# A change to a kernel

A Trainium2 kernel in raw Bass. Each change is traced through the code before it is run; then its result is given, and at the end why.

## The inputs

From the reference program:

~~~python
kernel_name = 'mk_conv_seq_d1_conv_nchw256_r4_8aa79f'
~~~

The reference program's inputs, by name, type and shape:

~~~text
x: float32 [16, 64, 16, 16]
L0_conv_norm1_g: float32 [64]
L0_conv_norm1_b: float32 [64]
L0_conv_in_w: float32 [192, 64]
L0_conv_in_b: float32 [192]
L0_conv_out_w: float32 [64, 64]
L0_conv_out_b: float32 [64]
L0_conv_proj_w: float32 [64, 64]
L0_conv_proj_b: float32 [64]
L0_conv_norm2_g: float32 [64]
L0_conv_norm2_b: float32 [64]
L0_conv_fc1_w: float32 [256, 64]
L0_conv_fc1_b: float32 [256]
L0_conv_fc2_w: float32 [64, 256]
L0_conv_fc2_b: float32 [64]
~~~

## The kernel

This version passes the check below.

~~~python
from contextlib import ExitStack
import numpy as np
import concourse.bass as bass
from concourse import mybir
F32 = mybir.dt.float32
F32R = mybir.dt.float32r
ALU = mybir.AluOpType
ACT = mybir.ActivationFunctionType
AX = mybir.AxisListType
B, C, HH, WW = 16, 64, 16, 16
WIN, SHIFT = 8, 4
HEADS = 8
D = C // HEADS
HIDDEN = 4 * C
EPS = 1e-6
P = 128
TOK = HH * WW
TILES = B // 2
L = WIN * WIN
PAIRS = TOK // L
BLK = TOK // P
GRP = BLK * 2
M2 = HIDDEN // P
STEP = 2 * TOK
STEPS = TILES // 2
ALL = TILES * TOK
MASK_SPLIT = 5
NV = 12
G1, B1, BQ, BV, OUTB, PROJB, G2, B2, FC2B, FC1B = 0, 1, 2, 4, 5, 6, 7, 8, 9, 10
NM = 12
EARLY = P + NM + NV + 3 * C
LATE = HIDDEN + M2 * C + 3 * P
def swin_block_kernel(nc, x_tok_d, x_ch_d, early_d, late_d, out_d):
    ctx = ExitStack()
    with ctx:
        def sb(name, shape, dtype=F32):
            return ctx.enter_context(nc.sbuf_tensor(name, shape, dtype))
        def bank(name):
            return ctx.enter_context(nc.psum_tensor(name, [P, 512], F32))
        def sem(name):
            return ctx.enter_context(nc.semaphore(name))
        x_tok = sb("x_tok", [P, ALL])
        x_ch = sb("x_ch", [P, ALL])
        early = sb("early", [P, EARLY])
        late = sb("late", [P, LATE])
        ident = early[:, 0:P]
        half_mask = early[:, P:P + 2]
        head_mask = early[:, P + 2:P + 2 + HEADS]
        row_mask = early[:, P + 10:P + 12]
        vec = early[:, P + NM:P + NM + NV]
        w_in_t = early[:, P + NM + NV:EARLY]
        w_fc1_t = late[:, 0:HIDDEN]
        w_fc2_t = late[:, HIDDEN:HIDDEN + M2 * C]
        w_v_x = late[0:C, LATE - 3 * P:LATE - 2 * P]
        out_w_x = late[0:C, LATE - 2 * P:LATE - P]
        proj_w_t = late[0:C, LATE - P:LATE]
        w_qk = sb("w_qk", [P, 2, P])
        w_v = sb("w_v", [P, P])
        b_qk = sb("b_qk", [P, 3])
        b_v = sb("b_v", [P, 1])
        w_out = sb("w_out", [P, 2, C])
        b_out = sb("b_out", [P, 1])
        w_fc1 = sb("w_fc1", [P, HIDDEN])
        w_fc1_r = sb("w_fc1_r", [P, 2, HIDDEN], F32R)
        b_fc1 = sb("b_fc1", [P, M2])
        zeros = sb("zeros", [P, P])
        stats1 = sb("stats1", [P, 2, GRP, 6])
        mv1 = sb("mv1", [P, 2, GRP, 2])
        var1 = sb("var1", [P, 2, GRP])
        rstd1 = sb("rstd1", [P, 2, GRP])
        stats2 = sb("stats2", [P, 2, GRP, 6])
        mv2 = sb("mv2", [P, 2, GRP, 2])
        var2 = sb("var2", [P, 2, GRP])
        rstd2 = sb("rstd2", [P, 2, GRP])
        minus_half = sb("minus_half", [P, GRP])
        xhat = sb("xhat", [P, 2, TOK])
        zhat = sb("zhat", [P, 2, TOK])
        xn = sb("xn", [P, 2, TOK])
        q_bd = sb("q_bd", [P, 2, PAIRS, P])
        k_ch = sb("k_ch", [P, 2, TOK])
        k_mask = sb("k_mask", [P, 2, PAIRS, HEADS, L])
        v_z = sb("v_z", [P, 2, PAIRS, P])
        row_max = sb("row_max", [P, 2, HEADS], F32R)
        minus_ident = sb("minus_ident", [P, P], F32R)
        probs = sb("probs", [P, 2, 512])
        probs_t = sb("probs_t", [P, 2, 512])
        row_sum = sb("row_sum", [P, 2, PAIRS, HEADS])
        recip = sb("recip", [P, PAIRS * HEADS])
        recip_x = sb("recip_x", [P, PAIRS * HEADS, 2 * D])
        recip_t = sb("recip_t", [P, 512])
        attn = sb("attn", [P, PAIRS, 2, L])
        y_all = sb("y_all", [P, ALL])
        z_all = sb("z_all", [P, 2, ALL], F32R)
        hidden = sb("hidden", [P, 2, 4, STEP])
        result = sb("result", [P, 2, STEP])
        ps_s = [bank("ps_s0"), bank("ps_s1")]
        ps_pt = bank("ps_pt")
        ps_u = [bank("ps_u0"), bank("ps_u1")]
        ps_m0, ps_m1, ps_m2 = bank("ps_m0"), bank("ps_m1"), bank("ps_m2")
        ps_h = [ps_s[0], ps_s[1], ps_pt, ps_m0]
        ps_f = ps_u
        s_early, s_late = sem("s_early"), sem("s_late")
        s_xtok, s_xch = [sem(f"s_xtok{i}") for i in range(4)], sem("s_xch")
        s_zeros = sem("s_zeros")
        s_ident, s_kmask0, s_centred1, s_centred2 = (
            sem("s_ident"), sem("s_kmask0"), sem("s_centred1"), sem("s_centred2"))
        s_zero, s_wqkv, s_bps, s_bias, s_lps, s_latew = (
            sem("s_zero"), sem("s_wqkv"), sem("s_bps"), sem("s_bias"), sem("s_lps"), sem("s_latew"))
        s_st1, s_mv1, s_var1, s_rstd1, s_xhat, s_x1, s_xn = (
            sem("s_st1"), sem("s_mv1"), sem("s_var1"), sem("s_rstd1"), sem("s_xhat"), sem("s_x1"), sem("s_xn"))
        s_qk, s_qkch, s_kmask, s_v, s_vz = (
            sem("s_qk"), sem("s_qkch"), sem("s_kmask"), sem("s_v"), sem("s_vz"))
        s_scores, s_max, s_shifted, s_exp, s_sum, s_pt, s_ptsb, s_pv = (
            sem("s_scores"), sem("s_max"), sem("s_shifted"), sem("s_exp"), sem("s_sum"), sem("s_pt"),
            sem("s_ptsb"), sem("s_pv"))
        s_recip, s_recx, s_r, s_rsb, s_attn, s_proj, s_y, s_yt = (
            sem("s_recip"), sem("s_recx"), sem("s_r"), sem("s_rsb"), sem("s_attn"), sem("s_proj"),
            sem("s_y"), sem("s_yt"))
        s_st2, s_mv2, s_var2, s_rstd2, s_zhat, s_zt, s_z, s_zlow = (
            sem("s_st2"), sem("s_mv2"), sem("s_var2"), sem("s_rstd2"), sem("s_zhat"), sem("s_zt"), sem("s_z"),
            sem("s_zlow"))
        s_fc1, s_gelu, s_fc2, s_res = sem("s_fc1"), sem("s_gelu"), sem("s_fc2"), sem("s_res")
        s_out = [sem(f"s_out{s}") for s in range(STEPS)]
        XTOK = [(0, 1), (1, 2), (2, 4), (4, 8)]
        def xtok_load(k):
            return next(i for i, (a, b) in enumerate(XTOK) if a <= k < b)
        def tile_ok(k):
            return 0 <= k < TILES
        block = ctx.enter_context(nc.Block())
        @block.sync
        def _(sp):
            for i, (a, b) in enumerate(XTOK):
                if i == 2:
                    sp.dma_start(late[:], late_d).then_inc(s_late, 16)
                sp.dma_start(x_tok[:, a * TOK:b * TOK], x_tok_d[:, a * TOK:b * TOK]).then_inc(s_xtok[i], 16)
            sp.dma_start(x_ch[:], x_ch_d).then_inc(s_xch, 16)
            for s in range(STEPS):
                sp.wait_ge(s_res, s + 1)
                sp.dma_start(out_d[:, s * STEP:(s + 1) * STEP], result[:, s % 2, :]).then_inc(s_out[s], 16)
            for s in range(STEPS):
                sp.wait_ge(s_out[s], 16)
        @block.tensor
        def _(pe):
            def scores(k, b, p):
                if k == 0 and p % 2 == 0:
                    pe.wait_ge(s_kmask, p // 2 + 1)
                    pe.wait_ge(s_kmask0, p // 2 + 1)
                if k >= 1 and p == 0:
                    pe.wait_ge(s_kmask, k + 2)
                if p == 0:
                    pe.wait_ge(s_qkch, 3 * k + 3)
                if k * PAIRS + p >= 2:
                    pe.wait_ge(s_exp, k * PAIRS + p - 1)
                nc.tensor.matmul(ps_s[p % 2][:], q_bd[:, b, p, :],
                                 k_mask[:, b, p].rearrange("q h j -> q (h j)"),
                                 start=True, stop=True).then_inc(s_scores, 1)
            def shift_scores(k, b, p):
                if k * PAIRS + p == 0:
                    pe.wait_ge(s_ident, 1)
                pe.wait_ge(s_max, k * PAIRS + p + 1)
                nc.tensor.matmul(ps_s[p % 2][:], minus_ident[:],
                                 row_max[:, p % 2, :].unsqueeze(2).to_broadcast([P, HEADS, L]),
                                 start=False, stop=True, skip_group_check=True).then_inc(s_shifted, 1)
            def transpose_probs(k, b, p):
                pe.wait_ge(s_exp, k * PAIRS + p + 1)
                if k * PAIRS + p >= 1:
                    pe.wait_ge(s_ptsb, k * PAIRS + p)
                for hp in range(4):
                    ins = nc.tensor.transpose(ps_pt[:, hp * P:(hp + 1) * P],
                                              probs[:, p % 2, hp * P:(hp + 1) * P], ident)
                ins.then_inc(s_pt, 1)
            def weigh_values(k, b, p):
                pe.wait_ge(s_ptsb, k * PAIRS + p + 1)
                if p == 0:
                    pe.wait_ge(s_vz, 4 * k + 4)
                    if k >= 2:
                        pe.wait_ge(s_attn, k - 1)
                for hp in range(4):
                    ins = nc.tensor.matmul(ps_u[b][32 * hp:32 * hp + 32, p * P:(p + 1) * P],
                                           v_z[:, b, p, 32 * hp:32 * hp + 32],
                                           probs_t[:, p % 2, hp * P:(hp + 1) * P],
                                           start=True, stop=True, tile_position=(0, 32 * hp))
                ins.then_inc(s_pv, 1)
            def x_transpose(k, b):
                pe.wait_ge(s_xhat, k + 1)
                if k >= 1:
                    pe.wait_ge(s_vz, 4 * k)
                for n in range(BLK):
                    ins = nc.tensor.transpose(ps_m0[:, n * P:(n + 1) * P],
                                              xhat[:, b, n * P:(n + 1) * P], ident)
                ins.then_inc(s_x1, 1)
            def project_qk(k, b):
                pe.wait_ge(s_xn, k + 1)
                for i in range(2):
                    ins = nc.tensor.matmul(ps_m0[:, i * TOK:(i + 1) * TOK], w_qk[:, i, :], xn[:, b, :],
                                           start=True, stop=True)
                ins.then_inc(s_qk, 1)
            def project_v(k, b):
                pe.wait_ge(s_qkch, 3 * k + 3)
                for n in range(BLK):
                    ins = nc.tensor.matmul(ps_m0[:, n * P:(n + 1) * P], xn[:, b, n * P:(n + 1) * P], w_v[:],
                                           start=True, stop=True)
                ins.then_inc(s_v, 1)
            def recip_transpose(k, b):
                pe.wait_ge(s_recx, k + 1)
                if k >= 2:
                    pe.wait_ge(s_zlow, 2 * k - 2)
                for p in range(PAIRS):
                    ins = nc.tensor.transpose(
                        ps_m1[:, p * P:(p + 1) * P],
                        recip_x[:, p * HEADS:(p + 1) * HEADS, :].rearrange("q h e -> q (h e)"), ident)
                ins.then_inc(s_r, 1)
            def project_out(k, b):
                pe.wait_ge(s_attn, k + 1)
                if k == 0:
                    pe.wait_ge(s_latew, 3)
                if k >= 1:
                    pe.wait_ge(s_centred2, k)
                for w in range(2):
                    ins = nc.tensor.matmul(ps_m2[C * w:C * w + C, 0:TOK], w_out[:, w, :], attn[:, :, w, :],
                                           start=True, stop=True)
                ins.then_inc(s_proj, 1)
            def y_transpose(k, b):
                pe.wait_ge(s_y, k + 1)
                for n in range(BLK):
                    ins = nc.tensor.transpose(ps_m2[:, n * P:(n + 1) * P],
                                              y_all[:, k * TOK + n * P:k * TOK + (n + 1) * P], ident)
                ins.then_inc(s_yt, 1)
            def z_transpose(k, b):
                pe.wait_ge(s_zhat, k + 1)
                pe.wait_ge(s_rsb, k + 1 + tile_ok(k + 1))
                for n in range(BLK):
                    ins = nc.tensor.transpose(ps_m1[:, n * P:(n + 1) * P],
                                              zhat[:, b, n * P:(n + 1) * P], ident)
                ins.then_inc(s_zt, 1)
            def fc1(s):
                pe.wait_ge(s_zlow, 4 * s + 4)
                if s == 0:
                    pe.wait_ge(s_latew, 8)
                for n in range(4):
                    w, m = n // M2, n % M2
                    if s >= 1:
                        pe.wait_ge(s_gelu, 4 * (s - 1) + n + 1)
                    for part in range(2):
                        ins = nc.tensor.matmul(ps_h[n][:], w_fc1_r[:, part, m * P:(m + 1) * P],
                                               z_all[:, w, s * STEP:(s + 1) * STEP],
                                               start=(part == 0), stop=(part == 1))
                    ins.then_inc(s_fc1, 1)
            def fc2(s):
                if s >= 2:
                    pe.wait_ge(s_res, s - 1)
                for m in range(M2):
                    for w in range(2):
                        n = w * M2 + m
                        pe.wait_ge(s_gelu, 4 * s + n + 1)
                        ins = nc.tensor.matmul(ps_f[s % 2][C * w:C * w + C, :], w_fc2_t[:, m * C:(m + 1) * C],
                                               hidden[:, s % 2, n, :], start=(m == 0), stop=(m == M2 - 1))
                ins.then_inc(s_fc2, 1)
            def tile(t, b):
                last = t == TILES - 1
                for p in range(PAIRS):
                    nk, nb, np_ = (t, b, p + 1) if p + 1 < PAIRS else (t + 1, 1 - b, 0)
                    more = not (last and p == PAIRS - 1)
                    if more:
                        scores(nk, nb, np_)
                    transpose_probs(t, b, p)
                    if p >= 1:
                        weigh_values(t, b, p - 1)
                    elif tile_ok(t - 1):
                        weigh_values(t - 1, 1 - b, PAIRS - 1)
                    if p == 0:
                        if tile_ok(t + 1):
                            project_qk(t + 1, 1 - b)
                        if tile_ok(t - 2):
                            y_transpose(t - 2, b)
                    if p == 1 and tile_ok(t - 1):
                        recip_transpose(t - 1, 1 - b)
                    if p == 2 and tile_ok(t + 1):
                        project_v(t + 1, 1 - b)
                    if p == 3:
                        if tile_ok(t - 1):
                            project_out(t - 1, 1 - b)
                        if tile_ok(t + 2):
                            x_transpose(t + 2, b)
                        if tile_ok(t - 2):
                            z_transpose(t - 2, b)
                    if more:
                        shift_scores(nk, nb, np_)
            def warm_up(columns):
                for _ in range(columns // P):
                    nc.tensor.matmul(ps_pt[:, 0:P], zeros[:], zeros[:], start=True, stop=True)
            pe.wait_ge(s_zeros, 1)
            warm_up(6 * P)
            pe.wait_ge(s_early, 16)
            for i in range(2):
                for w in range(2):
                    ins = nc.tensor.matmul(ps_u[1][C * w:C * w + C, i:i + 1], w_in_t[0:C, i * C:(i + 1) * C],
                                           vec[0:C, B1:B1 + 1], start=True, stop=True)
            ins.then_inc(s_bps, 1)
            warm_up(4 * P)
            x_transpose(0, 0)
            warm_up(2 * P)
            pe.wait_ge(s_wqkv, 4)
            project_qk(0, 0)
            pe.wait_ge(s_late, 16)
            pe.wait_ge(s_bias, 2)
            nc.tensor.matmul(ps_u[1][:, 0:C], out_w_x, proj_w_t[:, 0:C], start=True, stop=True)
            nc.tensor.matmul(ps_u[1][:, C:C + 1], proj_w_t, vec[0:C, OUTB:OUTB + 1],
                             start=True, stop=True)
            for m in range(M2):
                nc.tensor.matmul(ps_u[1][:, C + 1 + m:C + 2 + m], w_fc1_t[0:C, m * P:(m + 1) * P],
                                 vec[0:C, B2:B2 + 1], start=True, stop=True)
            nc.tensor.matmul(ps_u[1][:, C + 3:C + 4], w_v_x, vec[0:C, B1:B1 + 1],
                             start=True, stop=True).then_inc(s_lps, 1)
            warm_up(4 * P)
            project_v(0, 0)
            scores(0, 0, 0)
            x_transpose(1, 1)
            shift_scores(0, 0, 0)
            pe.wait_ge(s_latew, 6)
            for w in range(2):
                ins = nc.tensor.matmul(ps_u[1][C * w:C * w + C, C + 4:C + 5], w_out[:, w, :], b_v[:],
                                       start=True, stop=True)
            ins.then_inc(s_lps, 1)
            for t in range(TILES):
                tile(t, t % 2)
            weigh_values(TILES - 1, 1, PAIRS - 1)
            y_transpose(TILES - 2, 0)
            fc1(0)
            recip_transpose(TILES - 1, 1)
            fc1(1)
            project_out(TILES - 1, 1)
            z_transpose(TILES - 2, 0)
            y_transpose(TILES - 1, 1)
            fc2(0)
            fc1(2)
            fc2(1)
            z_transpose(TILES - 1, 1)
            fc1(3)
            fc2(2)
            fc2(3)
        @block.vector
        def _(dve):
            def bn_stats(k, b, groups, src, stats_b, s_st):
                for n in groups:
                    nc.vector.bn_stats(stats_b[:, b, n, :], src[:, n * C:(n + 1) * C]).then_inc(s_st, 1)
            def bn_aggr(k, b, stats_b, mv_b, s_st, s_mv):
                dve.wait_ge(s_st, GRP * k + GRP)
                for n in range(GRP):
                    ins = nc.vector.bn_aggr(mv_b[:, b, n, :], stats_b[:, b, n, :])
                ins.then_inc(s_mv, 1)
            def groups(ap):
                return ap.rearrange("q (n c) -> q n c", n=GRP)
            def centre(k, b, dst, src, mv_b, s_mv, s_done):
                dve.wait_ge(s_mv, k + 1)
                nc.vector.tensor_tensor(groups(dst[:, b, :]), groups(src),
                                        mv_b[:, b, :, 0:1].to_broadcast([P, GRP, C]),
                                        op=ALU.subtract).then_inc(s_done, 1)
            def scale(k, b, dst, rstd_b, s_centred, s_rstd, s_done):
                dve.wait_ge(s_centred, k + 1)
                dve.wait_ge(s_rstd, k + 1)
                nc.vector.tensor_tensor(groups(dst[:, b, :]), groups(dst[:, b, :]),
                                        rstd_b[:, b, :].unsqueeze(2).to_broadcast([P, GRP, C]),
                                        op=ALU.mult).then_inc(s_done, 1)
            def x_of(k):
                return x_tok[:, k * TOK:(k + 1) * TOK]
            def ln1_stats(k, b):
                dve.wait_ge(s_xtok[xtok_load(k)], 16)
                bn_stats(k, b, range(GRP), x_of(k), stats1, s_st1)
            def ln1_aggr(k, b):
                if k >= 2:
                    dve.wait_ge(s_rstd1, k - 1)
                bn_aggr(k, b, stats1, mv1, s_st1, s_mv1)
            def ln1_centre(k, b):
                if k >= 2:
                    dve.wait_ge(s_x1, k - 1)
                centre(k, b, xhat, x_of(k), mv1, s_mv1, s_centred1)
            def ln1_scale(k, b):
                scale(k, b, xhat, rstd1, s_centred1, s_rstd1, s_xhat)
            def ln2_stats(k, b):
                dve.wait_ge(s_yt, k + 1)
                bn_stats(k, b, range(GRP), ps_m2[:, 0:TOK], stats2, s_st2)
                bn_aggr(k, b, stats2, mv2, s_st2, s_mv2)
            def ln2_centre(k, b):
                if k >= 2:
                    dve.wait_ge(s_zt, k - 1)
                centre(k, b, zhat, ps_m2[:, 0:TOK], mv2, s_mv2, s_centred2)
            def ln2_scale(k, b):
                scale(k, b, zhat, rstd2, s_centred2, s_rstd2, s_zhat)
            def z_low(k, b):
                for w in range(2):
                    dve.wait_ge(s_z, 2 * k + w + 1)
                    nc.vector.tensor_tensor(z_all[C:P, w, k * TOK:(k + 1) * TOK], ps_m1[w * C:(w + 1) * C, 0:TOK],
                                            z_all[0:C, w, k * TOK:(k + 1) * TOK],
                                            op=ALU.subtract).then_inc(s_zlow, 1)
            def find_max(k, b, p):
                dve.wait_ge(s_scores, k * PAIRS + p + 1)
                if k * PAIRS + p >= 2:
                    dve.wait_ge(s_shifted, k * PAIRS + p - 1)
                nc.vector.tensor_reduce(row_max[:, p % 2, :], ps_s[p % 2][:].rearrange("q (h j) -> q h j", h=HEADS),
                                        axis=AX.X, op=ALU.max).then_inc(s_max, 1)
            def sum_rows(k, b, p):
                dve.wait_ge(s_exp, k * PAIRS + p + 1)
                nc.vector.tensor_reduce(row_sum[:, b, p, :],
                                        probs[:, p % 2, :].rearrange("q (h j) -> q h j", h=HEADS),
                                        axis=AX.X, op=ALU.add).then_inc(s_sum, 1)
            def reciprocal(k, b):
                dve.wait_ge(s_sum, PAIRS * k + PAIRS)
                if k >= 1:
                    dve.wait_ge(s_recx, k)
                nc.vector.reciprocal(recip[:], row_sum[:, b].rearrange("q p h -> q (p h)")).then_inc(s_recip, 1)
            def normalise_attn(k, b):
                dve.wait_ge(s_pv, PAIRS * k + PAIRS)
                dve.wait_ge(s_rsb, k + 1)
                if k >= 1:
                    dve.wait_ge(s_proj, k)
                nc.vector.tensor_tensor(attn[:].rearrange("q p w i -> q (p w i)"), ps_u[b][:], recip_t[:],
                                        op=ALU.mult).then_inc(s_attn, 1)
            def residual(k, b):
                dve.wait_ge(s_proj, k + 1)
                if k == 0:
                    dve.wait_ge(s_xch, 16)
                    dve.wait_ge(s_latew, 9)
                nc.vector.scalar_tensor_tensor(y_all[:, k * TOK:(k + 1) * TOK], ps_m2[:, 0:TOK], b_out[:, 0:1],
                                               x_ch[:, k * TOK:(k + 1) * TOK],
                                               op0=ALU.add, op1=ALU.add).then_inc(s_y, 1)
            def finish(s):
                dve.wait_ge(s_fc2, s + 1)
                dve.wait_ge(s_y, 2 * s + 2)
                if s >= 2:
                    dve.wait_ge(s_out[s - 2], 16)
                nc.vector.scalar_tensor_tensor(result[:, s % 2, :], ps_f[s % 2][:], vec[:, FC2B:FC2B + 1],
                                               y_all[:, s * STEP:(s + 1) * STEP],
                                               op0=ALU.add, op1=ALU.add).then_inc(s_res, 1)
            def tile(t, b):
                last = t == TILES - 1
                for p in range(PAIRS):
                    if p + 1 < PAIRS:
                        find_max(t, b, p + 1)
                    elif not last:
                        find_max(t + 1, 1 - b, 0)
                    if p == 0:
                        if tile_ok(t - 2):
                            residual(t - 2, b)
                        if tile_ok(t - 3):
                            z_low(t - 3, 1 - b)
                    if p == 2 and tile_ok(t - 1):
                        normalise_attn(t - 1, 1 - b)
                    if p == 3 and tile_ok(t - 2):
                        ln2_scale(t - 2, b)
                    sum_rows(t, b, p)
                    if p == 1:
                        if tile_ok(t - 2):
                            ln2_stats(t - 2, b)
                        if tile_ok(t + 2):
                            ln1_centre(t + 2, b)
                    if p == 2:
                        if tile_ok(t - 2):
                            ln2_centre(t - 2, b)
                        if tile_ok(t + 2):
                            ln1_scale(t + 2, b)
                    if p == 3:
                        reciprocal(t, b)
                        if tile_ok(t + 3):
                            ln1_stats(t + 3, 1 - b)
                            ln1_aggr(t + 3, 1 - b)
            def mask_k_first(half):
                dve.wait_ge(s_qkch, 1)
                for h in range(MASK_SPLIT):
                    ins = nc.vector.tensor_scalar(k_mask[:, 0, 2 * half:2 * half + 2, h, :],
                                                  k_ch[:, 0, half * P:(half + 1) * P].rearrange("q (p j) -> q p j", p=2),
                                                  head_mask[:, h:h + 1], None, op0=ALU.mult)
                ins.then_inc(s_kmask0, 1)
            nc.vector.memset(zeros[:], 0.0).then_inc(s_zeros, 1)
            ln1_stats(0, 0)
            ln1_aggr(0, 0)
            ln1_centre(0, 0)
            dve.wait_ge(s_early, 16)
            for w in range(2):
                nc.vector.tensor_scalar(w_qk[:, :, w * C:(w + 1) * C],
                                        w_in_t[:, 0:2 * C].rearrange("q (s e) -> q s e", s=2),
                                        vec[:, G1:G1 + 1], half_mask[:, w:w + 1],
                                        op0=ALU.mult, op1=ALU.mult).then_inc(s_wqkv, 1)
            ln1_scale(0, 0)
            for w in range(2):
                nc.vector.tensor_scalar(w_v[:].rearrange("q (h w d) -> q h w d", w=2, d=D)[:, :, w, :],
                                        w_in_t[:, 2 * C:3 * C].rearrange("q (h d) -> q h d", d=D),
                                        vec[:, G1:G1 + 1], half_mask[:, w:w + 1],
                                        op0=ALU.mult, op1=ALU.mult).then_inc(s_wqkv, 1)
            dve.wait_ge(s_bps, 1)
            nc.vector.tensor_tensor(b_qk[:, 0:2], ps_u[1][:, 0:2], vec[:, BQ:BQ + 2], op=ALU.add).then_inc(s_bias, 1)
            dve.wait_ge(s_bias, 1)
            nc.vector.tensor_scalar(b_qk[:, 2:3], b_qk[:, 0:1], float(D) ** -0.5, None,
                                    op0=ALU.mult).then_inc(s_bias, 1)
            nc.vector.tensor_scalar(minus_ident[:], ident, -1.0, None, op0=ALU.mult).then_inc(s_ident, 1)
            ln1_stats(1, 1)
            ln1_aggr(1, 1)
            ln1_centre(1, 1)
            mask_k_first(0)
            ln1_scale(1, 1)
            mask_k_first(1)
            find_max(0, 0, 0)
            dve.wait_ge(s_late, 16)
            nc.vector.tensor_scalar(w_fc1[:], w_fc1_t, vec[:, G2:G2 + 1], None, op0=ALU.mult).then_inc(s_latew, 1)
            dve.wait_ge(s_lps, 1)
            for w in range(2):
                nc.vector.tensor_scalar(w_out[:, w, :], ps_u[1][:, 0:C], row_mask[:, w:w + 1], None,
                                        op0=ALU.mult).then_inc(s_latew, 1)
            nc.vector.tensor_tensor(b_fc1[:], ps_u[1][:, C + 1:C + 1 + M2], vec[:, FC1B:FC1B + M2],
                                    op=ALU.add).then_inc(s_latew, 1)
            nc.vector.tensor_tensor(b_out[:], ps_u[1][:, C:C + 1], vec[:, PROJB:PROJB + 1],
                                    op=ALU.add).then_inc(s_latew, 1)
            nc.vector.tensor_tensor(b_v[:], ps_u[1][:, C + 3:C + 4], vec[:, BV:BV + 1],
                                    op=ALU.add).then_inc(s_latew, 1)
            dve.wait_ge(s_latew, 1)
            nc.vector.tensor_copy(w_fc1_r[:, 0, :], w_fc1[:]).then_inc(s_latew, 1)
            dve.wait_ge(s_latew, 7)
            nc.vector.tensor_tensor(w_fc1_r[:, 1, :], w_fc1[:], w_fc1_r[:, 0, :], op=ALU.subtract).then_inc(s_latew, 1)
            dve.wait_ge(s_latew, 5)
            dve.wait_ge(s_lps, 2)
            nc.vector.tensor_tensor(b_out[:], b_out[:], ps_u[1][:, C + 4:C + 5], op=ALU.add).then_inc(s_latew, 1)
            ln1_stats(2, 0)
            ln1_aggr(2, 0)
            for t in range(TILES):
                tile(t, t % 2)
            residual(TILES - 2, 0)
            z_low(TILES - 3, 1)
            ln2_stats(TILES - 2, 0)
            normalise_attn(TILES - 1, 1)
            ln2_centre(TILES - 2, 0)
            ln2_scale(TILES - 2, 0)
            residual(TILES - 1, 1)
            finish(0)
            z_low(TILES - 2, 0)
            ln2_stats(TILES - 1, 1)
            ln2_centre(TILES - 1, 1)
            ln2_scale(TILES - 1, 1)
            finish(1)
            z_low(TILES - 1, 1)
            finish(2)
            finish(3)
        @block.scalar
        def _(act):
            def evacuate_xn(k, b):
                act.wait_ge(s_x1, k + 1)
                if k >= 2:
                    act.wait_ge(s_v, k - 1)
                nc.scalar.activation(xn[:, b, :], ps_m0[:, 0:TOK], ACT.Copy).then_inc(s_xn, 1)
            def evacuate_qk(k, b):
                act.wait_ge(s_qk, k + 1)
                if k >= 2:
                    act.wait_ge(s_kmask, k)
                nc.scalar.activation(k_ch[:, b, :], ps_m0[:, TOK:2 * TOK], ACT.Identity,
                                     bias=b_qk[:, 1:2]).then_inc(s_qkch, 1)
                if k >= 2:
                    act.wait_ge(s_scores, PAIRS * k - PAIRS)
                for w in range(2):
                    r = slice(C * w, C * w + C)
                    nc.scalar.activation(q_bd[r, b, :, w * L:(w + 1) * L],
                                         ps_m0[r, 0:TOK].rearrange("q (p i) -> q p i", p=PAIRS),
                                         ACT.Identity, bias=b_qk[r, 2:3], scale=float(D) ** -0.5).then_inc(s_qkch, 1)
            def evacuate_v(k, b):
                act.wait_ge(s_v, k + 1)
                if k >= 2:
                    act.wait_ge(s_pv, PAIRS * k - PAIRS)
                for r in range(2):
                    for u in range(2):
                        c = slice(2 * D * u, 2 * D * u + 2 * D)
                        nc.scalar.activation(
                            v_z[L * u:L * u + L, b].rearrange("q (n r) (a e) -> q r n a e", r=2, e=4 * D)[:, r, :, :, c],
                            ps_m0[L * r:L * r + L, 0:TOK].rearrange("q (n a e) -> q n a e", n=BLK, e=4 * D)[:, :, :, c],
                            ACT.Copy).then_inc(s_vz, 1)
            def exponentiate(k, b, p):
                act.wait_ge(s_shifted, k * PAIRS + p + 1)
                if k * PAIRS + p >= 2:
                    act.wait_ge(s_pt, k * PAIRS + p - 1)
                    act.wait_ge(s_sum, k * PAIRS + p - 1)
                nc.scalar.activation(probs[:, p % 2, :], ps_s[p % 2][:], ACT.Exp).then_inc(s_exp, 1)
            def evacuate_pt(k, b, p):
                act.wait_ge(s_pt, k * PAIRS + p + 1)
                if k * PAIRS + p >= 2:
                    act.wait_ge(s_pv, k * PAIRS + p - 1)
                nc.scalar.activation(probs_t[:, p % 2, :], ps_pt[:], ACT.Copy).then_inc(s_ptsb, 1)
            def evacuate_r(k, b):
                act.wait_ge(s_r, k + 1)
                if k >= 1:
                    act.wait_ge(s_attn, k)
                nc.scalar.activation(recip_t[:], ps_m1[:], ACT.Copy).then_inc(s_rsb, 1)
            def evacuate_z(k, b):
                act.wait_ge(s_zt, k + 1)
                for w in range(2):
                    nc.scalar.activation(z_all[0:C, w, k * TOK:(k + 1) * TOK], ps_m1[w * C:(w + 1) * C, 0:TOK],
                                         ACT.Copy).then_inc(s_z, 1)
            def gelu(s, ns=range(4)):
                for n in ns:
                    act.wait_ge(s_fc1, 4 * s + n + 1)
                    if s >= 2:
                        act.wait_ge(s_fc2, s - 1)
                    nc.scalar.activation(hidden[:, s % 2, n, :], ps_h[n][:], ACT.Gelu,
                                         bias=b_fc1[:, n % M2:n % M2 + 1]).then_inc(s_gelu, 1)
            def tile(t, b):
                last = t == TILES - 1
                for p in range(PAIRS):
                    evacuate_pt(t, b, p)
                    if p + 1 < PAIRS:
                        exponentiate(t, b, p + 1)
                    elif not last:
                        exponentiate(t + 1, 1 - b, 0)
                    if p == 1 and tile_ok(t - 1):
                        evacuate_r(t - 1, 1 - b)
                    if p == 0 and tile_ok(t + 1):
                        evacuate_qk(t + 1, 1 - b)
                    if p == 2 and tile_ok(t + 1):
                        evacuate_v(t + 1, 1 - b)
                    if p == 3:
                        if tile_ok(t + 2):
                            evacuate_xn(t + 2, b)
                        if tile_ok(t - 2):
                            evacuate_z(t - 2, b)
            act.dma_start(early[:], early_d).then_inc(s_early, 16)
            evacuate_xn(0, 0)
            act.wait_ge(s_bias, 2)
            act.wait_ge(s_zero, 3)
            evacuate_qk(0, 0)
            evacuate_v(0, 0)
            exponentiate(0, 0, 0)
            evacuate_xn(1, 1)
            for t in range(TILES):
                tile(t, t % 2)
            act.wait_ge(s_latew, 4)
            gelu(0, range(2))
            evacuate_r(TILES - 1, 1)
            gelu(0, range(2, 4))
            gelu(1)
            evacuate_z(TILES - 2, 0)
            gelu(2)
            evacuate_z(TILES - 1, 1)
            gelu(3)
        @block.gpsimd
        def _(pool):
            def rstd(k, b, mv_b, var_b, rstd_b, s_mv, s_var, s_rstd):
                pool.wait_ge(s_mv, k + 1)
                nc.gpsimd.tensor_scalar(var_b[:, b, :], mv_b[:, b, :, 1], 1.0, EPS,
                                        op0=ALU.mult, op1=ALU.add).then_inc(s_var, 1)
                pool.wait_ge(s_var, k + 1)
                nc.gpsimd.tensor_tensor(rstd_b[:, b, :], var_b[:, b, :], minus_half[:],
                                        op=ALU.pow).then_inc(s_rstd, 1)
            def rstd_1(k, b):
                rstd(k, b, mv1, var1, rstd1, s_mv1, s_var1, s_rstd1)
            def rstd_2(k, b):
                rstd(k, b, mv2, var2, rstd2, s_mv2, s_var2, s_rstd2)
            def mask_k(k, b, pairs, heads):
                pool.wait_ge(s_qkch, 3 * k + 1)
                if k >= 2:
                    pool.wait_ge(s_scores, PAIRS * k - PAIRS)
                n = len(pairs)
                for h in heads:
                    ins = nc.gpsimd.tensor_scalar(
                        k_mask[:, b, pairs[0]:pairs[0] + n, h, :],
                        k_ch[:, b, pairs[0] * L:(pairs[0] + n) * L].rearrange("q (p j) -> q p j", p=n),
                        head_mask[:, h:h + 1], 0.0, op0=ALU.mult, op1=ALU.add)
                ins.then_inc(s_kmask, 1)
            def expand_recip(k, b):
                pool.wait_ge(s_recip, k + 1)
                if k >= 1:
                    pool.wait_ge(s_r, k)
                nc.gpsimd.tensor_scalar(recip_x[:], recip[:].unsqueeze(2).to_broadcast([P, PAIRS * HEADS, 2 * D]),
                                        1.0, 0.0, op0=ALU.mult, op1=ALU.add).then_inc(s_recx, 1)
            def tile(t, b):
                if tile_ok(t - 1):
                    expand_recip(t - 1, 1 - b)
                if tile_ok(t + 2):
                    rstd_1(t + 2, b)
                if tile_ok(t + 1):
                    mask_k(t + 1, 1 - b, range(PAIRS), range(HEADS))
                if tile_ok(t - 2):
                    rstd_2(t - 2, b)
            nc.gpsimd.memset(minus_half[:], -0.5).then_inc(s_zero, 1)
            nc.gpsimd.memset(q_bd[:], 0.0).then_inc(s_zero, 1)
            nc.gpsimd.memset(v_z[:], 0.0).then_inc(s_zero, 1)
            pool.wait_ge(s_zero, 1)
            rstd_1(0, 0)
            rstd_1(1, 1)
            pool.wait_ge(s_early, 16)
            mask_k(0, 0, range(0, 2), range(MASK_SPLIT, HEADS))
            mask_k(0, 0, range(2, 4), range(MASK_SPLIT, HEADS))
            for t in range(TILES):
                tile(t, t % 2)
            expand_recip(TILES - 1, 1)
            rstd_2(TILES - 2, 0)
            rstd_2(TILES - 1, 1)
def kernel(**inputs):
    import concourse.bacc as bacc
    from concourse.bass_utils import run_bass_kernel_spmd
    a = {k.replace("L0_conv_", ""): np.asarray(v) for k, v in inputs.items()}
    f = a["x"].dtype
    xr = np.roll(a["x"], (-SHIFT, -SHIFT), (2, 3)).reshape(2, TILES, C, HH // WIN, WIN, WW // WIN, WIN)
    x_ch = xr.transpose(0, 2, 1, 3, 5, 4, 6).reshape(P, ALL)
    x_tok = xr.transpose(5, 4, 6, 1, 3, 0, 2).reshape(P, ALL)
    q = np.arange(P)
    ident = np.eye(P, dtype=f)
    masks = np.zeros((P, NM), f)
    masks[q, q // C] = 1
    masks[q, 2 + q % C // D] = 1
    masks[q, 10 + q // D % 2] = 1
    def heads_twice(v):
        return v.reshape(-1, HEADS, 1, D).repeat(2, 2).reshape(-1, P)
    def twice(v):
        return np.concatenate([v, v], 0)
    in_b = a["in_b"].reshape(3, C)
    vecs = np.stack([twice(a["norm1_g"]), twice(a["norm1_b"]), twice(in_b[0]), twice(in_b[1]), heads_twice(in_b[2])[0],
                     twice(a["out_b"]), twice(a["proj_b"]), twice(a["norm2_g"]), twice(a["norm2_b"]),
                     twice(a["fc2_b"]), a["fc1_b"][:P], a["fc1_b"][P:]], 1)
    early = np.concatenate([ident, masks, vecs, twice(a["in_w"].T)], 1)
    proj_w_t = np.concatenate([a["proj_w"].T, a["proj_w"].T], 1)
    late = np.concatenate([twice(a["fc1_w"].T),
                           a["fc2_w"].T.reshape(M2, P, C).transpose(1, 0, 2).reshape(P, M2 * C),
                           twice(heads_twice(a["in_w"][2 * C:].T)), twice(heads_twice(a["out_w"])),
                           twice(proj_w_t)], 1)
    nc = bacc.Bacc("TRN2", target_bir_lowering=False, num_devices=1)
    arrays, args = {}, []
    for name, v in (("x_tok_d", x_tok), ("x_ch_d", x_ch), ("early_d", early), ("late_d", late)):
        arrays[name] = np.ascontiguousarray(v)
        args.append(nc.dram_tensor(name, v.shape, mybir.dt.from_np(v.dtype), kind="ExternalInput").ap())
    args.append(nc.dram_tensor("out_d", (P, ALL), F32, kind="ExternalOutput").ap())
    swin_block_kernel(nc, *args)
    r = run_bass_kernel_spmd(nc, [arrays], core_ids=[0])
    out = np.asarray(r.results[0]["out_d"]).reshape(2, C, TILES, HH // WIN, WW // WIN, WIN, WIN)
    out = out.transpose(0, 2, 1, 3, 5, 4, 6).reshape(B, C, HH, WW)
    return np.roll(out, (SHIFT, SHIFT), (2, 3))
~~~

## The check

Each version is built for the chip and then run in the instruction-level simulator with its race detector on. The run must end, and the outputs must be finite and agree with the reference within bounds. A version can fail by a data race, a semaphore race, a deadlock, NaN or inf, wrong values, a read of memory that it has not written, or a refusal by the build. The simulator fills memory that was never written with NaN and refuses most reads of bytes that still belong to an earlier tile.

## Change 1, to the kernel above

~~~diff
--- before.py
+++ after.py
@@ -124,6 +124,9 @@
         XTOK = [(0, 1), (1, 2), (2, 4), (4, 8)]
         def xtok_load(k):
             return next(i for i, (a, b) in enumerate(XTOK) if a <= k < b)
+        def columns(s):
+            n = 2 if s == STEPS - 1 else 1
+            return [slice(i * STEP // n, (i + 1) * STEP // n) for i in range(n)]
         def tile_ok(k):
             return 0 <= k < TILES
         block = ctx.enter_context(nc.Block())
@@ -135,10 +138,12 @@
                 sp.dma_start(x_tok[:, a * TOK:b * TOK], x_tok_d[:, a * TOK:b * TOK]).then_inc(s_xtok[i], 16)
             sp.dma_start(x_ch[:], x_ch_d).then_inc(s_xch, 16)
             for s in range(STEPS):
-                sp.wait_ge(s_res, s + 1)
-                sp.dma_start(out_d[:, s * STEP:(s + 1) * STEP], result[:, s % 2, :]).then_inc(s_out[s], 16)
+                for i, c in enumerate(columns(s)):
+                    sp.wait_ge(s_res, s + 1 + i)
+                    sp.dma_start(out_d[:, s * STEP + c.start:s * STEP + c.stop],
+                                 result[:, s % 2, c]).then_inc(s_out[s], 16)
             for s in range(STEPS):
-                sp.wait_ge(s_out[s], 16)
+                sp.wait_ge(s_out[s], 16 * len(columns(s)))
         @block.tensor
         def _(pe):
             def scores(k, b, p):
@@ -233,11 +238,11 @@
                     ins = nc.tensor.transpose(ps_m1[:, n * P:(n + 1) * P],
                                               zhat[:, b, n * P:(n + 1) * P], ident)
                 ins.then_inc(s_zt, 1)
-            def fc1(s):
+            def fc1(s, ns=range(4)):
                 pe.wait_ge(s_zlow, 4 * s + 4)
                 if s == 0:
                     pe.wait_ge(s_latew, 8)
-                for n in range(4):
+                for n in ns:
                     w, m = n // M2, n % M2
                     if s >= 1:
                         pe.wait_ge(s_gelu, 4 * (s - 1) + n + 1)
@@ -249,13 +254,14 @@
             def fc2(s):
                 if s >= 2:
                     pe.wait_ge(s_res, s - 1)
-                for m in range(M2):
-                    for w in range(2):
-                        n = w * M2 + m
-                        pe.wait_ge(s_gelu, 4 * s + n + 1)
-                        ins = nc.tensor.matmul(ps_f[s % 2][C * w:C * w + C, :], w_fc2_t[:, m * C:(m + 1) * C],
-                                               hidden[:, s % 2, n, :], start=(m == 0), stop=(m == M2 - 1))
-                ins.then_inc(s_fc2, 1)
+                pe.wait_ge(s_gelu, 4 * s + 4)
+                for c in columns(s):
+                    for m in range(M2):
+                        for w in range(2):
+                            ins = nc.tensor.matmul(ps_f[s % 2][C * w:C * w + C, c], w_fc2_t[:, m * C:(m + 1) * C],
+                                                   hidden[:, s % 2, w * M2 + m, c],
+                                                   start=(m == 0), stop=(m == M2 - 1))
+                    ins.then_inc(s_fc2, 1)
             def tile(t, b):
                 last = t == TILES - 1
                 for p in range(PAIRS):
@@ -326,12 +332,13 @@
                 tile(t, t % 2)
             weigh_values(TILES - 1, 1, PAIRS - 1)
             y_transpose(TILES - 2, 0)
+            recip_transpose(TILES - 1, 1)
             fc1(0)
-            recip_transpose(TILES - 1, 1)
-            fc1(1)
             project_out(TILES - 1, 1)
+            fc1(1, range(1))
             z_transpose(TILES - 2, 0)
             y_transpose(TILES - 1, 1)
+            fc1(1, range(1, 4))
             fc2(0)
             fc1(2)
             fc2(1)
@@ -425,13 +432,14 @@
                                                x_ch[:, k * TOK:(k + 1) * TOK],
                                                op0=ALU.add, op1=ALU.add).then_inc(s_y, 1)
             def finish(s):
-                dve.wait_ge(s_fc2, s + 1)
                 dve.wait_ge(s_y, 2 * s + 2)
                 if s >= 2:
                     dve.wait_ge(s_out[s - 2], 16)
-                nc.vector.scalar_tensor_tensor(result[:, s % 2, :], ps_f[s % 2][:], vec[:, FC2B:FC2B + 1],
-                                               y_all[:, s * STEP:(s + 1) * STEP],
-                                               op0=ALU.add, op1=ALU.add).then_inc(s_res, 1)
+                for i, c in enumerate(columns(s)):
+                    dve.wait_ge(s_fc2, s + 1 + i)
+                    nc.vector.scalar_tensor_tensor(result[:, s % 2, c], ps_f[s % 2][:, c], vec[:, FC2B:FC2B + 1],
+                                                   y_all[:, s * STEP + c.start:s * STEP + c.stop],
+                                                   op0=ALU.add, op1=ALU.add).then_inc(s_res, 1)
             def tile(t, b):
                 last = t == TILES - 1
                 for p in range(PAIRS):
@@ -526,17 +534,17 @@
             residual(TILES - 2, 0)
             z_low(TILES - 3, 1)
             ln2_stats(TILES - 2, 0)
+            ln2_centre(TILES - 2, 0)
             normalise_attn(TILES - 1, 1)
-            ln2_centre(TILES - 2, 0)
             ln2_scale(TILES - 2, 0)
             residual(TILES - 1, 1)
-            finish(0)
             z_low(TILES - 2, 0)
             ln2_stats(TILES - 1, 1)
             ln2_centre(TILES - 1, 1)
             ln2_scale(TILES - 1, 1)
+            finish(0)
+            z_low(TILES - 1, 1)
             finish(1)
-            z_low(TILES - 1, 1)
             finish(2)
             finish(3)
         @block.scalar
@@ -546,12 +554,13 @@
                 if k >= 2:
                     act.wait_ge(s_v, k - 1)
                 nc.scalar.activation(xn[:, b, :], ps_m0[:, 0:TOK], ACT.Copy).then_inc(s_xn, 1)
-            def evacuate_qk(k, b):
+            def evacuate_k(k, b):
                 act.wait_ge(s_qk, k + 1)
                 if k >= 2:
                     act.wait_ge(s_kmask, k)
                 nc.scalar.activation(k_ch[:, b, :], ps_m0[:, TOK:2 * TOK], ACT.Identity,
                                      bias=b_qk[:, 1:2]).then_inc(s_qkch, 1)
+            def evacuate_q(k, b):
                 if k >= 2:
                     act.wait_ge(s_scores, PAIRS * k - PAIRS)
                 for w in range(2):
@@ -602,6 +611,8 @@
                 last = t == TILES - 1
                 for p in range(PAIRS):
                     evacuate_pt(t, b, p)
+                    if p == 0 and tile_ok(t + 1):
+                        evacuate_k(t + 1, 1 - b)
                     if p + 1 < PAIRS:
                         exponentiate(t, b, p + 1)
                     elif not last:
@@ -609,7 +620,7 @@
                     if p == 1 and tile_ok(t - 1):
                         evacuate_r(t - 1, 1 - b)
                     if p == 0 and tile_ok(t + 1):
-                        evacuate_qk(t + 1, 1 - b)
+                        evacuate_q(t + 1, 1 - b)
                     if p == 2 and tile_ok(t + 1):
                         evacuate_v(t + 1, 1 - b)
                     if p == 3:
@@ -621,20 +632,21 @@
             evacuate_xn(0, 0)
             act.wait_ge(s_bias, 2)
             act.wait_ge(s_zero, 3)
-            evacuate_qk(0, 0)
+            evacuate_k(0, 0)
+            evacuate_q(0, 0)
             evacuate_v(0, 0)
             exponentiate(0, 0, 0)
             evacuate_xn(1, 1)
             for t in range(TILES):
                 tile(t, t % 2)
             act.wait_ge(s_latew, 4)
+            evacuate_r(TILES - 1, 1)
             gelu(0, range(2))
-            evacuate_r(TILES - 1, 1)
+            evacuate_z(TILES - 2, 0)
             gelu(0, range(2, 4))
             gelu(1)
-            evacuate_z(TILES - 2, 0)
+            evacuate_z(TILES - 1, 1)
             gelu(2)
-            evacuate_z(TILES - 1, 1)
             gelu(3)
         @block.gpsimd
         def _(pool):
~~~

### Trace

1. The hunks, in order.
- `columns(s)`: one slice 0:512 for s = 0..2; two slices 0:256 and 256:512 for s = 3 (STEP = 512, STEPS = 4).
- SP: one store per slice, waiting `s_res >= s + 1 + i`; the final wait is `16 * len(columns(s))`.
- PE `fc1` gains `ns`. `fc2` waits `s_gelu >= 4s + 4` once, loops over slices of `ps_f[s % 2]`, and increments `s_fc2` per slice.
- PE tail: `recip_transpose(7)` moves before `fc1(0)`; `fc1(1)` is split around `z_transpose(6)` and `y_transpose(7)`.
- DVE `finish`: one read of `ps_f[s % 2][:, c]` per slice, waiting `s_fc2 >= s + 1 + i`.
- DVE tail: `ln2_centre(6)` moves earlier; `finish(0)` and `finish(1)` move later.
- ACT: `evacuate_qk` is split into `evacuate_k` and `evacuate_q`, with `exponentiate(t, b, 1)` between them.
- ACT tail: `evacuate_r(7)`, `evacuate_z(6)` and `evacuate_z(7)` move earlier.

2. The k/q split, counts. `s_qkch` still runs k, q, q on ACT: 3k+1, 3k+2, 3k+3. `mask_k` waits 3k+1; `scores` and `project_v` wait 3k+3. `evacuate_q` drops the `s_qk` wait, but `evacuate_k` stands before it in ACT's strict FIFO with `act.wait_ge(s_qk, k + 1)`.

3. The k/q split, deadlock? In tile t at p = 0, ACT runs `evacuate_pt(t,0)`, then `evacuate_k(t+1)`, which waits `s_qk >= t+2`.
- PE at p = 0 runs `scores(t,1)`, `transpose_probs(t,0)`, `weigh_values(t-1,3)`, `project_qk(t+1)`.
- `scores(t,1)` needs `s_exp >= 4t` and `transpose_probs(t,0)` needs `s_exp >= 4t+1`, both issued in ACT's previous tile.
- `project_qk` needs `s_xn >= t+2`, from `evacuate_xn(t+1)` in tile t-1, or the prologue for t = 0.
- None needs `exponentiate(t,1)`.
- The `s_kmask >= k` wait for k = 2 is met by the two prologue `mask_k` calls. For k = 7, the value 7 comes from `mask_k(5)`.
No cycle. `ps_m0` is next written by `project_v`, behind 3k+3.

4. Tail, deadlock? The sequences are run together.
- PE `weigh_values(7,3)` gives `s_pv` = 32; DVE `residual(6)` gives `s_y` = 7; PE `y_transpose(6)` gives `s_yt` = 7.
- PE `recip_transpose(7)` waits `s_recx >= 8` (Pool `expand_recip(7)` after `reciprocal(7)`) and `s_zlow >= 12` (DVE `z_low(5)`, second in the tail, fed by `evacuate_z(5)` in tile 7). Both are met.
- ACT `evacuate_r(7)` gives `s_rsb` = 8; its `s_attn >= 7` came in tile 7.
- DVE `ln2_stats(6)`, `ln2_centre(6)` (`s_centred2` = 7), `normalise_attn(7)` (`s_attn` = 8), `ln2_scale(6)` (`s_zhat` = 7, after Pool `rstd_2(6)`).
- PE `fc1(0)` gives `s_fc1` = 4; `project_out(7)` finds `s_attn` 8 and `s_centred2` 7.
- `fc1(1, range(1))` waits `s_gelu >= 1`, from `gelu(0, range(2))`.
- `z_transpose(6)` waits `s_zhat >= 7`, `s_rsb >= 8`. ACT `evacuate_z(6)` follows, then `gelu(0, 2..3)` gives `s_gelu` = 4.
- `y_transpose(7)` waits `residual(7)`. `fc1(1, 1..3)` waits `s_gelu` 2, 3, 4. `fc2(0)` waits 4. `fc1(2)` waits `s_zlow >= 12` and `s_gelu` 5..8 from `gelu(1)`. `fc2(1)` waits 8.
- DVE `z_low(6)`, then LN2 of tile 7 gives `s_zhat` = 8 before `finish(0)`. PE `z_transpose(7)`, ACT `evacuate_z(7)`, DVE `finish(0)`, `z_low(7)` give `s_zlow` = 16.
- `gelu(2)` waits `s_fc2 >= 1`; `fc1(3)` waits `s_gelu` 9..12; `fc2(2)` waits `s_res >= 1`; `gelu(3)` waits `s_fc2 >= 2`; `fc2(3)` waits `s_res >= 2` and `s_gelu >= 16`.
Every wait is reached.

5. `ps_m1` in the tail. `recip_transpose(7)` writes after `z_low(5)` has read (`s_zlow >= 12`). `z_transpose(6)` writes after `evacuate_r(7)` (`s_rsb >= 8`). Does `z_transpose(7)` overwrite before `z_low(6)` reads? It waits `s_zhat >= 8` from `ln2_scale(7)`, which DVE runs after `z_low(6)`; `z_low(6)` itself waits `evacuate_z(6)`. That chain closes it.

6. `ps_m2` and `ps_u`. `project_out(7)` waits `s_centred2 >= 7`, after the last read of tile 6's transpose. `fc2(0)` writes `ps_u[0]`, last read by `normalise_attn(6)`, which `project_out(6)` already waited for. `fc2(1)` writes `ps_u[1]` after `project_out(7)` waited `s_attn >= 8`. `fc2(2)` and `fc2(3)` wait for `finish(0)` and `finish(1)` through `s_res >= s - 1`, values 1 and 2.

7. `fc1(0)` writes `ps_s[0]`, `ps_s[1]`, `ps_pt`, `ps_m0`. Their last ACT readers are covered by `s_exp >= 32` in `transpose_probs(7,3)`, `s_ptsb >= 32` in `weigh_values(7,3)` and `s_vz >= 32` in `weigh_values(7,0)`, all earlier on PE.

8. Accumulation in `fc2(3)`. Slice 0:256 runs m = 0 (`start`) for w = 0, 1, on partitions 0-63 and 64-127, then m = 1. Slice 256:512 starts only after that group is complete. The Trainium skill, "PSUM — Partial Sum Buffer", states that a first matmul clears written-bits over the bank and quadrants, not data. The finished first half keeps its values.

9. Counts for s = 3. `s_fc2`: 1, 2, 3, then 4 after slice 0 and 5 after slice 1. `finish(3)` waits 4 and 5; `s_res` becomes 4 and 5; SP waits 4 and 5. `s_out[3]` takes two DMAs, and the only wait on it is for 32, the full count. `finish(3)` waits `s_out[1] >= 16` before writing `result[:, 1]`. The DRAM ranges are disjoint.

10. The bank in `fc2(3)` against `finish(3)`. `ps_f[1]` is `ps_u[1]`, shape [128, 512] fp32, 2 KiB per partition: one bank.
- PE slice 0 writes columns 0:256 and `ins.then_inc(s_fc2, 1)` gives 4.
- PE slice 1 issues four matmuls into columns 256:512, over all four quadrants. No wait stands between the slices; `s_res >= 2` and `s_gelu >= 16` both precede the loop.
- DVE passes `dve.wait_ge(s_fc2, 4)` and reads `ps_f[1][:, 0:256]` on 128 partitions.
Is that read ordered against slice 1's writes? DVE waits only for slice 0, and PE never waits for `s_res >= 4`. The same page of the Trainium skill states that two engines on one bank and quadrant collide even at disjoint columns, and that PSUM is to be guarded by bank, not by address. A VectorE read and TensorE writes on bank `ps_u1` are therefore unordered on every schedule.

11. Weighing. No deadlock, miscount or unwritten read was found in steps 2 to 9. The one fault is step 10: the missing order between the first-half read and the second-half matmuls in `ps_u1` is structural, and is met at the very end of the run. The byte ranges are disjoint, so a pass remains possible if the detector tracks PSUM by address only. The forecast is a data race in the form of a PSUM bank conflict.

Verdict before the run: it fails with a data race (chance of passing: 27 in 100).

### Result

The version failed with a data race.

~~~text
PsumBankConflict: PSUM bank conflict (core 0): DVE READ(ps_u1) and the earlier PE WRITE(ps_u1) both use PSUM bank 4, partitions 0-31, and nothing orders them: the earlier instruction is PE instruction #526 and engine DVE is only synchronized with PE instructions through #523.
Prior Instruction I-905 :  PE Matmult out=[dt.float32@ps_u1_set+256:[[512, 64], [1, 256]]] in=[dt.float32@hidden_set+2816:[[4096, 128], [1, 256]], dt.float32@late_set+320:[[768, 128], [1, 64]]] start_tensor_calc=False stop_tensor_calc=True tile_size=(128, 64) tile_position=(0, 0) 
Current Instruction I-1480 : DVE TensorScalarPtr wait:S[s_fc2]>=4 out=[dt.float32@result_set+512:[[1024, 128], [1, 256]]] in=[dt.float32@ps_u1_set:[[512, 128], [1, 256]], dt.float32@early_set+149:[[344, 128], [1, 1]], dt.float32@y_all_set+1536:[[2048, 128], [1, 256]]] op0=AluOpType.add reverse0=False op1=AluOpType.add reverse1=False apply_transpose=False is_tensor_scalar_addr=False is_scalar_tensor_tensor=True is_tensor_tensor_scan=False negate_second_output=False  update:S[s_res]++1
~~~

## Trying a fix

Step 10 found it: DVE's `s_fc2` >= 4 covers PE through #523, slice 0's end; #526 writes `ps_u1` at +256. The halves need separate banks or an added wait. `ps_m1` preserves overlap and is free: `fc1(3)` waits `s_zlow` >= 16, after its last reads.

~~~diff
--- before.py
+++ after.py
@@ -100,4 +100,6 @@
         ps_h = [ps_s[0], ps_s[1], ps_pt, ps_m0]
         ps_f = ps_u
+        def fc2_bank(s, c):
+            return ps_m1 if c.start else ps_f[s % 2]
         s_early, s_late = sem("s_early"), sem("s_late")
         s_xtok, s_xch = [sem(f"s_xtok{i}") for i in range(4)], sem("s_xch")
@@ -259,5 +261,5 @@
                     for m in range(M2):
                         for w in range(2):
-                            ins = nc.tensor.matmul(ps_f[s % 2][C * w:C * w + C, c], w_fc2_t[:, m * C:(m + 1) * C],
+                            ins = nc.tensor.matmul(fc2_bank(s, c)[C * w:C * w + C, c], w_fc2_t[:, m * C:(m + 1) * C],
                                                    hidden[:, s % 2, w * M2 + m, c],
                                                    start=(m == 0), stop=(m == M2 - 1))
@@ -438,5 +440,5 @@
                 for i, c in enumerate(columns(s)):
                     dve.wait_ge(s_fc2, s + 1 + i)
-                    nc.vector.scalar_tensor_tensor(result[:, s % 2, c], ps_f[s % 2][:, c], vec[:, FC2B:FC2B + 1],
+                    nc.vector.scalar_tensor_tensor(result[:, s % 2, c], fc2_bank(s, c)[:, c], vec[:, FC2B:FC2B + 1],
                                                    y_all[:, s * STEP + c.start:s * STEP + c.stop],
                                                    op0=ALU.add, op1=ALU.add).then_inc(s_res, 1)
~~~

The second half now accumulates in `ps_m1`, so the first-half read of `ps_u1` meets no later PE write. The new risk is reuse of `ps_m1`: `z_low(7)` waits for both copies of `evacuate_z(7)`, and its own reads precede `s_zlow` = 16, which `fc1(3)` awaits before `fc2(3)`. No count or PSUM total changes. A second fault could only lie in the last few instructions, which look ordered. Chance of passing: 93 in 100.

The patched version passed the check.

The run confirms that the second half in `ps_m1` cures the conflict; the patched version was not run on a chip. The column split and the early read stay, so no overlap is given up. The order for `ps_m1` stands in `fc1(3)`, whose wait for `s_zlow >= 16` precedes `fc2(3)` on PE; `fc2(3)` also waits for `s_res >= 2`, which comes from `finish(1)`, issued after `z_low(7)` on DVE. The forecast's "could only lie in the last few instructions" is false: the final comparison of outputs was also still to come.

## Why change 1 failed

The Trainium skill, "PSUM — Partial Sum Buffer", gives the deciding rule: two engines on one bank and quadrant at once collide even at disjoint columns. In the original kernel the one `s_fc2` increment followed all matmuls of the step, so `finish` read after every write. By that page, an overlap on a chip raises `PSUM_COLLISION` and can corrupt the read (not run).

The trace in hindsight. Step 10 decided it: it treated the two slices as one bank and applied the bank rule to disjoint columns. The result settles the doubt in step 11: the detector reports by bank and partitions, not by address alone. The patched version keeps the reordered tails, the k/q split and the semaphore counts, and its pass agrees with steps 2 to 9 as far as the simulator goes. Step 5 also bears on the patch, which reuses `ps_m1` after `evacuate_z(7)` and `z_low(7)`, the readers of one tile more than the step followed.

To carry over. When a matmul output is split into column slices so that another engine can start reading the first slice early, check whether the slices share a PSUM bank and quadrant. If they do, the read must be ordered against the later slice's matmuls as well, or that slice must lie in another bank or in other quadrants.
